# A change to a kernel

A Trainium2 kernel in raw Bass. Each change is traced through the code before it is run; then its result is given, and at the end why.

## The inputs

From the reference program:

~~~python
kernel_name = 'mk_gnn_ffn_d2_gnn_r8_9b8a14'
~~~

The reference program's inputs, by name, type and shape:

~~~text
x: float32 [1250, 512]
src: int32 [40000]
dst: int32 [40000]
L0_gnn_Ws_self: float32 [3, 512, 512]
L0_gnn_Ws_neigh: float32 [3, 512, 512]
L0_gnn_bs: float32 [3, 512]
L0_ffn_gate_w: float32 [16, 512]
L0_ffn_expert_bias: float32 [16]
L0_ffn_shared_gate_up: float32 [1024, 512]
L0_ffn_shared_down: float32 [512, 512]
L0_ffn_expert_gate_up: float32 [16, 1024, 512]
L0_ffn_expert_down: float32 [16, 512, 512]
L1_gnn_norm1_g: float32 [512]
L1_gnn_norm1_b: float32 [512]
L1_gnn_norm2_g: float32 [512]
L1_gnn_norm2_b: float32 [512]
L1_gnn_W_conv: float32 [512, 512]
L1_gnn_b_conv: float32 [512]
L1_gnn_Wq: float32 [512, 512]
L1_gnn_Wk: float32 [512, 512]
L1_gnn_Wv: float32 [512, 512]
L1_gnn_Wo: float32 [512, 512]
L1_gnn_proj: float32 [256, 64]
L1_ffn_input_patterns: float32 [256, 512]
L1_ffn_process_input_weights: float32 [1024, 256]
L1_ffn_process_values: float32 [1024, 256]
L1_ffn_output_input_weights: float32 [256, 256]
L1_ffn_output_patterns: float32 [256, 512]
~~~

## The kernel

This version passes the check below. Parts that the changes do not touch are left out, as marked.

~~~python
from contextlib import ExitStack
import concourse.bass as bass
import concourse.mybir as mybir
F32 = mybir.dt.float32
BF16 = mybir.dt.bfloat16
FP16 = mybir.dt.float16
I32 = mybir.dt.int32
U32 = mybir.dt.uint32
ALU = mybir.AluOpType
ACT = mybir.ActivationFunctionType
AX = mybir.AxisListType
N_TOK, D = 1250, 512
TP = 125
NT = N_TOK // TP
KD = D // 128
TOK_CHUNKS = [(0, 418), (418, 416), (834, 416)]
N_EDGES = 40000
ECH = N_EDGES // TP
RUN = 4
RUNS = ECH // RUN
assert RUNS * RUN == ECH
N_GNN = 3
LN_EPS, BN_EPS = 1e-5, 1e-5
N_EXP, TOP_K, D_FF = 16, 3, 512
SLOTS = 128
MIN_BLOCKS = -(-N_TOK * TOP_K // SLOTS)
MAX_BLOCKS = (N_TOK * TOP_K + N_EXP * SLOTS) // SLOTS
HEADS, DH, M_FEAT, N_DENSE = 8, 64, 256, 256
K_EPS = 1e-6
N_IN, N_PROC, D_PV, N_OUT, K_PROC = 256, 1024, 256, 256, 128
REPLACED = -3.0e38
class Lane:
    def __init__(self, sem):
        self.sem, self.steps, self.count, self.seen = sem, [], 0, {}
    def wait(self, *tokens):
        for t in tokens:
            if t is None:
                continue
            if isinstance(t, list):
                self.wait(*t)
                continue
            sem, value = t
            if self.seen.get(id(sem), 0) < value:
                self.seen[id(sem)] = value
                self.steps.append(lambda e, sem=sem, value=value: e.wait_ge(sem, value))
    def do(self, fn, *tokens):
        self.wait(*tokens)
        self.count += 1
        self.steps.append(lambda e: fn(e).then_inc(self.sem, 1))
        return (self.sem, self.count)
    def raw(self, fn, *tokens):
        self.wait(*tokens)
        self.steps.append(fn)
    def split(self, fn, *tokens):
        self.wait(*tokens)
        self.count += 1
        self.steps.append(fn)
        return (self.sem, self.count)
    def run(self, eng):
        for s in self.steps:
            s(eng)
class Landing:
    def __init__(self, sem):
        self.sem, self.total = sem, 0
    def dma(self, lane, out, in_, *tokens):
        lane.wait(*tokens)
        self.total += 16
        lane.steps.append(lambda e: e.dma_start(out, in_).then_inc(self.sem, 16))
        return (self.sem, self.total)
def build(nc, a, upto=9):
    ctx = ExitStack()
    with ctx:
        def sb(name, shape, dt=F32):
            return ctx.enter_context(nc.sbuf_tensor("sb_" + name, shape, dt))[:]
        def sem(name):
            return ctx.enter_context(nc.semaphore(name))
        PE, DVE, SC, POOL = (Lane(sem("done_" + n)) for n in ("pe", "dve", "act", "pool"))
        SP = Lane(sem("done_sp"))
        def landing(name):
            return Landing(sem("ld_" + name))
        x_res = sb("x_res", [TP, NT, D])
        PITCH = TP + TP % 2
        a_reg = sb("a_reg", [128, NT * NT * PITCH])
        half_a = NT * NT * PITCH // 2
        adj = [part.bitcast(BF16).rearrange("p (s t n) -> p s t n", s=NT, t=NT)
               for part in (a_reg[0:TP, 0:half_a], a_reg[0:TP, half_a:])]
        htok = sb("htok", [TP, NT, D])
        hT = sb("hT", [128, KD, N_TOK])
        z_reg = sb("z_reg", [128, NT * D])
        z_part = [part.rearrange("p (t n) -> p t n", n=D)
                  for part in (z_reg[0:TP, 0:NT * D // 2].bitcast(BF16), z_reg[0:TP, NT * D // 2:].bitcast(BF16))]
        w_reg = sb("w_reg", [128, 2, 6 * 1024])
        w_conv = sb("w_conv", [128, KD, D])
        blk = sb("blk", [128, 3584])
        ident = sb("ident", [128, 128])
        inv_deg = sb("inv_deg", [TP, NT])
        deg3 = sb("deg3", [TP, NT, 3])
        stats = sb("stats", [TP, NT, 6])
        mv = sb("mv", [TP, NT, 2])
        rstd = sb("rstd", [TP, NT])
        eps = sb("eps", [128, 1])
        ones_row = sb("ones_row", [1, TP])
        bias_rows = blk[0:1, 0:N_GNN * D].rearrange("p (l d) -> p l d", d=D)
        tmp = blk[0:TP, 1536:2560].rearrange("p (l d) -> p l d", d=D)
        psum = ctx.enter_context(nc.psum_tensor("psum", [128, 8, 512], F32))
        bank_free = [None] * 8
        turn = [0]
        def bank(lo=0, hi=8):
            b = lo + turn[0] % (hi - lo)
            turn[0] += 1
            return b
        def group(out, pairs):
            def fn(e):
                for n, (l, r) in enumerate(pairs):
                    ins = e.matmul(out, l, r, start=(n == 0), stop=(n == len(pairs) - 1))
                return ins
            return fn
        def pipeline(n, *stages):
            for t in range(n + len(stages) - 1):
                for s in reversed(range(len(stages))):
                    if 0 <= t - s < n:
                        stages[s](t - s)
        ld_x = landing("x")
        x_dram = a["x"].rearrange("(t p) d -> p t d", p=TP)
        ld_x.dma(SP, x_res[0:112], x_dram[0:112])
        x_in = ld_x.dma(SP, x_res[112:TP], x_dram[112:TP])
        src_i = z_reg[0:TP, 0:ECH].bitcast(I32)
        dst_i = z_reg[0:TP, ECH:2 * ECH].bitcast(I32)
# ... lines 129 to 136 left out
        o += RUN * 63
        assert o <= NT * D
        spare = htok.rearrange("p t n -> p (t n)")
        w_row = NT * PITCH // 2
        *parts4, lo_junk = (
            spare[:, j * w_row:(j + 1) * w_row].bitcast(BF16).rearrange("p (t n) -> p t n", n=PITCH)[:, :, 0:TP]
            for j in range(5))
        a_parts = [parts4[0:2], parts4[2:4]]
        a_row = spare[:, 5 * w_row:5 * w_row + N_TOK]
        a_row_t = a_row.rearrange("p (t n) -> p t n", n=TP)
        ld_edges = landing("edges")
        ld_edges.dma(SC, src_i, a["src"])
        edges_in = ld_edges.dma(SC, dst_i, a["dst"])
        ld_w0 = landing("w0")
        w_gnn = w_reg.rearrange("p s n -> p (s n)").rearrange("p (m k n) -> p m k n", m=6, k=KD)
        ld_w0.dma(SP, bias_rows[:], a["L0_gnn_bs"])
        w0_in = ld_w0.dma(SP, w_reg.rearrange("p s n -> p (s n)"), a["w_gnn"])
        ld_wc = landing("wc")
        wc_in = ld_wc.dma(SP, w_conv.rearrange("p k n -> p (k n)"), a["L1_gnn_W_conv"])
        sel = sb("sel", [TP, NT, NT], BF16)
        zeros = sb("zeros", [1, 512], BF16)
        ramps = blk[0:NT, 2560:2560 + 2 * RUNS].rearrange("p (a c) -> p a c", a=2)
        t_id0 = POOL.do(lambda e: e.memset(ident, 0.0))
        t_id = POOL.do(lambda e: e.affine_select(out=ident, in_=ident, compare_op=ALU.not_equal, fill=1.0,
                                                 base=0, pattern=[[-1, 128]], channel_multiplier=1), t_id0)
        POOL.do(lambda e: e.iota(node_iota, [[1, N_TOK]], base=0, channel_multiplier=0,
                                 allow_small_or_imprecise_dtypes=True))
        POOL.do(lambda e: e.iota(ramps[:, 0, :], [[1, RUNS]], base=1, channel_multiplier=0,
                                 allow_small_or_imprecise_dtypes=True))
        t_iota = POOL.do(lambda e: e.iota(ramps[:, 1, :], [[-1, RUNS]], base=RUNS, channel_multiplier=0,
                                          allow_small_or_imprecise_dtypes=True))
        ident_b = sb("ident_b", [TP, TP], BF16)
        lo_sum = sb("lo_sum", [TP, NT])
        lo_flag = sb("lo_flag", [1, 1], I32)
        ones_tp = sb("ones_tp", [TP, 1])
        DVE.do(lambda e: e.tensor_copy(ident_b, ident[0:TP, 0:TP]), t_id)
        DVE.do(lambda e: e.memset(ones_tp, 1.0))
        t_c0 = DVE.do(lambda e: e.memset(sel, 0.0))
        sel_flat = sel.rearrange("p a b -> p (a b)")
        DVE.do(lambda e: e.memset(sel_flat[:, 0:NT * NT:NT + 1], 1.0), t_c0)
        DVE.do(lambda e: e.memset(sel_flat[:, NT:NT * NT:NT + 1], -1.0))
        DVE.do(lambda e: e.memset(zeros, 0.0))
        DVE.do(lambda e: e.memset(ones_row, 1.0))
        t_const = DVE.do(lambda e: e.memset(eps, LN_EPS))
        DVE.do(lambda e: e.tensor_copy(src_f, src_i), edges_in)
        t_dst = DVE.do(lambda e: e.tensor_copy(dst_f, dst_i))
        ge = htok[:, 0:4, :].rearrange("p a b -> p (a b)").bitcast(BF16)[:, 0:NT * ECH].rearrange(
            "p (b c) -> p b c", c=ECH)
        for b in range(NT):
            t_ge = DVE.do(lambda e, b=b: e.tensor_scalar(ge[:, b, :], dst_f, float(TP * b), None, ALU.is_ge), t_dst)
        t_cnt = PE.do(group(psum[0:NT, 6, 0:ECH], [(sel[:, b, :], ge[:, b, :]) for b in range(NT)]), t_ge, t_const)
        has = blk[0:NT, 2880:3200].rearrange("p (c a) -> p c a", a=RUN)
        span = blk[0:NT, 3200:3200 + 2 * RUNS].rearrange("p (a c) -> p a c", a=2)
        reach = sb("reach", [NT, 2])
        span_i = sb("span_i", [NT, 2], I32)
        t = DVE.do(lambda e: e.tensor_copy(has.rearrange("p c a -> p (c a)"), psum[0:NT, 6, 0:ECH]), t_cnt)
        bank_free[6] = t
        for j in range(1, RUN):
# ... lines 195 to 204 left out
        def layer_norm(dst, src, ready):
            for i in range(NT):
                t = DVE.do(lambda e, i=i: e.bn_stats(stats[:, i, :], src[:, i, :]), ready[i])
            for i in range(NT):
                t2 = DVE.do(lambda e, i=i: e.bn_aggr(mv[:, i, :], stats[:, i, :]), t)
            t = SC.do(lambda e: e.activation(rstd, mv[:, :, 1], ACT.Sqrt, bias=eps[0:TP, :]), t2, t_const)
            t = DVE.do(lambda e: e.reciprocal(rstd, rstd), t)
            return [DVE.do(lambda e, i=i: e.tensor_scalar(dst[:, i, :], src[:, i, :], mv[:, i, 0:1],
                                                          rstd[:, i:i + 1], ALU.subtract, ALU.mult), t)
                    for i in range(NT)]
        def to_features(src, ready, free=None, relu=False, banks=(0, 8), engines=None):
            out = []
            for i in range(NT):
                out.append(turn_tile(src, i, ready[i], free, relu, banks))
            return out
        def turn_tile(src, i, ready, free, relu, banks=(0, 8), row=None):
            b = bank(*banks)
            row = i if row is None else row
            def fn(e):
                for k in range(KD):
                    ins = e.transpose(psum[:, b, k * TP:(k + 1) * TP], src[:, row, k * 128:(k + 1) * 128],
                                      ident[0:TP, 0:TP])
                return ins
            t = PE.do(fn, ready, bank_free[b], t_id)
            view = psum[:, b, 0:KD * TP].rearrange("p (k n) -> p k n", k=KD)
            dst = hT[:, :, i * TP:(i + 1) * TP]
            if relu:
                t = SC.do(lambda e: e.activation(dst, view, ACT.Relu), t, free)
            else:
                t = SC.do(lambda e: e.copy(dst, view), t, free)
            bank_free[b] = t
            return t
        s_hot, s_used = sem("hot_ready"), sem("hot_used")
        def build_bucket_dve(e, b, state):
            first = e.value_load(span_i[b:b + 1, 0:1], min_val=0, max_val=RUNS - 1)
            number = e.value_load(span_i[b:b + 1, 1:2], min_val=1, max_val=RUNS)
            before = state.get("turns", 0)
            with e.Fori(0, number) as i:
                run = e.bass.s_assert_within(
                    first + i, 0, RUNS - 1,
                    skip_runtime_bounds_check_because="first + number <= RUNS by their computation")
                for j in range(RUN):
                    chunk = run * RUN + j
                    e.wait_ge(s_used, (before + i) * RUN + (j + 1))
                    e.tensor_scalar(hot_dst[j], node_iota[:, b * TP:(b + 1) * TP],
                                    dst_f[:, bass.ds(chunk, 1)], None, ALU.is_equal)
                    e.tensor_scalar(hot_src[j], node_iota, src_f[:, bass.ds(chunk, 1)], None,
                                    ALU.is_equal).then_inc(s_hot, 1)
# ... lines 253 to 277 left out
        def bucket_sum(b):
            pb = 3 * (b % 2)
            DVE.raw(lambda e: build_bucket_dve(e, b, dve_state), t_span, t_iota)
            t = PE.do(lambda e: build_bucket_pe(e, b, pe_state, pb), t_span, t_const,
                      [bank_free[pb + n] for n in range(3)])
            summed[b] = t
# ... lines 284 to 297 left out
        def bucket_turn(b):
            for part in range(2):
                for s0 in range(0, NT, 8):
                    ns = min(8, NT - s0)
                    q = 6 + turn[0] % 2
                    turn[0] += 1
                    out = psum[0:TP, q, :].bitcast(BF16)
                    def fn(e, part=part, s0=s0, ns=ns, out=out):
                        for s in range(ns):
                            ins = e.transpose(out[:, s * PITCH:s * PITCH + TP], a_parts[b % 2][part][:, s0 + s, :], ident_b)
                        return ins
                    t = PE.do(fn, rows[b], bank_free[q], t_const)
                    bank_free[q] = SC.do(lambda e, part=part, s0=s0, ns=ns, out=out: e.copy(
                        adj[part][:, s0:s0 + ns, b, 0:TP],
                        out[:, 0:ns * PITCH].rearrange("p (s n) -> p s n", n=PITCH)[:, :, 0:TP]), t)
            parts_free[b % 2] = t
            adj_done.append(bank_free[q])
        turned = to_features(htok, ln_ready)
        pipeline(NT, bucket_sum, bucket_out, bucket_turn)
        t = DVE.do(lambda e: e.tensor_reduce(inv_deg, deg3, AX.X, ALU.add), adj_done[-1])
        t = DVE.do(lambda e: e.tensor_scalar(inv_deg, inv_deg, 1.0, None, ALU.max), t)
        t_inv = DVE.do(lambda e: e.reciprocal(inv_deg, inv_deg), t)
        t = DVE.do(lambda e: e.tensor_reduce(lo_sum[:, 0:1], lo_sum, AX.X, ALU.add), adj_done[-1])
        t = PE.do(lambda e: e.matmul(psum[0:1, 6, 0:1], lo_sum[:, 0:1], ones_tp, start=True, stop=True), t,
                  bank_free[6])
        t_flag = bank_free[6] = DVE.do(lambda e: e.tensor_scalar(lo_flag, psum[0:1, 6, 0:1], 1.0, None, ALU.min), t)
        big = {}
        def load_flag(e):
            big["flag"] = e.value_load(lo_flag[0:1, 0:1], min_val=0, max_val=1)
        PE.raw(load_flag, t_flag)
        def z_tiles(w, ready, free, third, diff):
            out, diff_free = [], [None, None]
            parts = z_part + [third]
            for i in range(NT):
# ... lines 332 to 334 left out
                d = diff[:, i % 2, :]
                t = SC.do(lambda e, i=i, b=b: e.copy(parts[0][:, i, :], psum[0:TP, b, :]), t, free)
                t = bank_free[b] = DVE.do(lambda e, i=i, b=b, d=d: e.tensor_tensor(
                    d, psum[0:TP, b, :], parts[0][:, i, :], ALU.subtract), t, diff_free[i % 2])
# ... lines 339 to 343 left out
        def neighbours(out, parts, i, *tokens):
            def pairs(adj_parts):
                return [(a_part[:, s, i, 0:TP], z_[:, s, :])
                        for a_part in adj_parts for s in range(NT) for z_ in parts]
            def fn(e):
                with e.If(big["flag"] > 0):
                    group(out, pairs(adj))(e).then_inc(PE.sem, 1)
                with e.Else():
                    group(out, pairs(adj[:1]))(e).then_inc(PE.sem, 1)
            return PE.split(fn, *tokens)
        h_ready, z_free, self_free = turned, adj_done[-1], [None, None]
        PE.wait(w0_in)
        htok_third = htok[:, 5:NT, :].rearrange("p t n -> p (t n)").bitcast(BF16).rearrange("p (t n) -> p t n", n=D)
        for l in range(N_GNN):
            w_self, w_neigh = w_gnn[:, 2 * l], w_gnn[:, 2 * l + 1]
            z_ready, parts = z_tiles(w_neigh, h_ready, z_free, htok_third, htok[:, 3:5, :])
            last = l == N_GNN - 1
            new = {}
            def sums(i):
                bs, bn = bank(), bank()
                t_s = PE.do(group(psum[0:TP, bs, :], [(hT[:, k, i * TP:(i + 1) * TP], w_self[:, k, :])
                                                      for k in range(KD)] + [(ones_row, bias_rows[:, l, :])]),
                            bank_free[bs])
                t_n = neighbours(psum[0:TP, bn, :], parts, i, z_ready, bank_free[bn])
                r = i % 3
                t = SC.do(lambda e: e.copy(tmp[:, i % 2, :], psum[0:TP, bs, :]), t_s, self_free[i % 2])
                bank_free[bs] = t
                t = DVE.do(lambda e: e.scalar_tensor_tensor(htok[:, r, :], psum[0:TP, bn, :], inv_deg[:, i:i + 1],
                                                            tmp[:, i % 2, :], ALU.mult, ALU.add), t, t_n, t_inv,
                           new.get(i - 3))
                bank_free[bn] = self_free[i % 2] = t
                if last:
                    t = DVE.do(lambda e: e.tensor_tensor(x_res[:, i, :], x_res[:, i, :], htok[:, r, :], ALU.add), t)
                new[i] = t
            def turns(i):
                new[i] = turn_tile(htok, i, new[i], None, True, row=i % 3)
            if last:
                pipeline(NT, sums)
            else:
                pipeline(NT, sums, turns)
            h_ready = [new[i] for i in range(NT)]
            z_free = (PE.sem, PE.count)
        x_ready = h_ready
        t_l0 = (PE.sem, PE.count)
        if upto >= 2:
            def expert_views(slot):
                w = w_reg[:, slot, :]
                return (w[:, 0:4096].rearrange("p (k n) -> p k n", k=KD),
                        w[:, 4096:6144].rearrange("p (k n) -> p k n", k=KD))
            ld_slot = [landing("slot0"), landing("slot1")]
            shared_in = ld_slot[1].dma(SP, w_reg[:, 1, :], a["w_shared"], t_l0)
            slot_in = {0: ld_slot[0].dma(SP, w_reg[:, 0, :], a["w_expert"][0], t_l0)}
            gate_w = sb("gate_w", [128, KD, N_EXP])
            bias16 = blk[0:TP, 0:16]
            ld_r = landing("router")
            ld_r.dma(SC, gate_w.rearrange("p k n -> p (k n)"), a["L0_ffn_gate_w"])
            router_in = ld_r.dma(SC, bias16, a["L0_ffn_expert_bias"].partition_broadcast(TP), t_l0)
            ln_ready = layer_norm(htok, x_res, x_ready)
            turned = to_features(htok, ln_ready)
            rows_dram = nc.dram_tensor("rows", [N_TOK, D], F32).ap()
            list_dram = nc.dram_tensor("slot_tokens", [MAX_BLOCKS * SLOTS, 1], I32).ap()
            outs_dram = nc.dram_tensor("slot_outs", [MAX_BLOCKS * SLOTS, D], F32).ap()
            ld_rows = landing("rows")
            r_view = rows_dram.rearrange("(t p) d -> p t d", p=TP)
            ld_rows.dma(SC, r_view[0:112], htok[0:112], ln_ready)
            rows_out = ld_rows.dma(SC, r_view[112:TP], htok[112:TP])
            rt = blk[0:TP, 16:16 + 2400]
            zero_list = blk[:, 2600:2600 + MAX_BLOCKS].bitcast(I32)
            t = DVE.do(lambda e: e.memset(zero_list, 0), t_l0)
            ld_list = landing("list")
            list_zero = ld_list.dma(SC, list_dram.rearrange("(p c) o -> p (c o)", p=128), zero_list, t)
            zero_rows = blk[:, 2660:3172]
            t = DVE.do(lambda e: e.memset(zero_rows, 0.0), t_l0)
            ld_fill = landing("fill")
            spare = MAX_BLOCKS - MIN_BLOCKS
            outs_filled = ld_fill.dma(SC, outs_dram[MIN_BLOCKS * SLOTS:, :].rearrange("(b p) d -> p b d", p=SLOTS),
                                      zero_rows.unsqueeze(1).to_broadcast([128, spare, D]), t)
            def small(n, w=N_EXP * NT):
                return rt[:, n * w:(n + 1) * w]
            def by_tile(v):
                return v.rearrange("p (t n) -> p t n", t=NT)
# ... lines 425 to 436 left out
            before = sb("before", [TP, TP], BF16)
# ... lines 438 to 442 left out
            POOL.do(lambda e: e.iota(exp_iota, [[0, NT], [1, N_EXP]], base=0, channel_multiplier=0,
                                     allow_small_or_imprecise_dtypes=True), t_l0)
            t_tok = POOL.do(lambda e: e.iota(tok_id, [[TP, NT]], base=0, channel_multiplier=1))
            t = POOL.do(lambda e: e.memset(before, 1.0))
# ... lines 447 to 451 left out
            def logits(e):
                for i in range(NT):
                    for k in range(KD):
                        ins = e.matmul(psum[0:TP, lb, i * N_EXP:(i + 1) * N_EXP], hT[:, k, i * TP:(i + 1) * TP],
                                       gate_w[:, k, :], start=(k == 0), stop=(k == KD - 1))
                return ins
# ... lines 458 to 483 left out
            def ranks(e):
                for i in range(NT):
                    for j in range(i + 1):
                        e.matmul(psum[0:TP, rb, i * N_EXP:(i + 1) * N_EXP], before if j == i else ones_b[:, 0:TP],
                                 picked[:, j, :], start=(j == 0), stop=(j == i))
                for j in range(NT):
                    ins = e.matmul(psum[:, rb, 256:256 + N_EXP], ones_b, picked[:, j, :],
                                   start=(j == 0), stop=(j == NT - 1))
                return ins
# ... lines 493 to 512 left out
            for i in range(NT):
                for k in range(TOP_K):
                    POOL.wait(t_slot, t_tok, list_zero)
                    ld_scatter.total += 16
                    POOL.steps.append(lambda e, i=i, k=k: e.indirect_dma_start(
                        list_dram, bass.IndirectOffsetOnAxis(ap=slot_i[:, k, i:i + 1], axis=0),
                        tok_id[:, i:i + 1], None).then_inc(ld_scatter.sem, 16))
            list_out = (ld_scatter.sem, ld_scatter.total)
            w_gu, w_dn = expert_views(1)
            hid_s = z_reg[:, 0:KD * N_TOK].rearrange("p (k n) -> p k n", k=KD)
            sil = sb("sil", [128, 2, 418])
# ... lines 524 to 526 left out
            def shared_up(n):
                c, f = steps[n]
                o, w = TOK_CHUNKS[c]
                bg, bu = bank(), bank()
                t_g = PE.do(group(psum[:, bg, 0:w], [(w_gu[:, k, f * 128:(f + 1) * 128], hT[:, k, o:o + w])
                                                     for k in range(KD)]), turned, shared_in, bank_free[bg])
                t_u = PE.do(group(psum[:, bu, 0:w], [(w_gu[:, k, D_FF + f * 128:D_FF + (f + 1) * 128],
                                                      hT[:, k, o:o + w]) for k in range(KD)]), bank_free[bu])
                t = SC.do(lambda e: e.activation(sil[:, n % 2, 0:w], psum[:, bg, 0:w], ACT.Silu), t_g, sil_free[n % 2])
# ... lines 536 to 543 left out
            for i in range(NT):
                b = bank()
                t = PE.do(group(psum[0:TP, b, :], [(hid_s[:, k, i * TP:(i + 1) * TP], w_dn[:, k, :])
                                                   for k in range(KD)]), hid_ready[-1], bank_free[b])
                bank_free[b] = DVE.do(lambda e, i=i, b=b: e.tensor_tensor(
                    x_res[:, i, :], x_res[:, i, :], psum[0:TP, b, :], ALU.add), t)
                x_ready.append(bank_free[b])
            t_shared = (PE.sem, PE.count)
            xg = blk[:, 0:512]
            xgT = blk[:, 512:1024].rearrange("p (k n) -> p k n", k=KD)
            hid = blk[:, 1024:1536]
            hidT = blk[:, 1536:2048].rearrange("p (k n) -> p k n", k=KD)
            silg = blk[:, 2048:2560].rearrange("p (h n) -> p h n", h=2)
            y_blk = blk[:, 2560:3072]
            idx = blk[:, 3072:3073].bitcast(I32)
            s_idx, s_row, s_out = sem("idx_in"), sem("rows_in"), sem("block_out")
            s_xt, s_xe, s_gu, s_hid, s_ht, s_he, s_dn, s_y = (sem(n) for n in (
                "x_turned", "x_copied", "gate_up", "hidden", "hid_turned", "hid_copied", "down", "y_ready"))
            HF = D_FF // 2
            def row_of(e, g):
                return e.bass.s_assert_within(
                    g, 0, MAX_BLOCKS - 1,
                    skip_runtime_bounds_check_because="the experts' blocks are at most MAX_BLOCKS in all") * SLOTS
            def loops(e, body, before_expert=None, after_expert=None):
                done = 0
                for x in range(N_EXP):
                    if before_expert:
                        before_expert(e, x)
                    number = e.value_load(n_blk_i[0:1, x:x + 1], min_val=1, max_val=10)
                    with e.Fori(0, number) as i:
                        body(e, x, done + i)
                    done = e.snap(done + number)
                    if after_expert:
                        after_expert(e, x)
                return done
            s_pass = sem("gather_may_go")
            def pool_blocks(e):
                total = e.value_load(n_blk_i[0:1, N_EXP:N_EXP + 1], min_val=N_EXP, max_val=MAX_BLOCKS)
                with e.Fori(0, total) as g:
                    e.wait_ge(s_xt, g + 1)
                    e.dma_start(idx, list_dram[bass.ds(row_of(e, g), SLOTS), :]).then_inc(s_idx, 16)
                    e.wait_ge(s_idx, g * 16 + 16)
                    e.sem_inc(s_pass, 1)
                    e.indirect_dma_start(xg, None, rows_dram,
                                         bass.IndirectOffsetOnAxis(ap=idx, axis=0)).then_inc(s_row, 16)
            POOL.raw(pool_blocks, t_nblk, list_out, rows_out, t_rank, t_shared, outs_filled, list_zero)
            def pe_block(e, x, g):
                w_gu, w_dn = expert_views(x % 2)
                e.wait_ge(s_row, g * 16 + 16)
                for k in range(KD):
                    ins = e.transpose(psum[:, 0, k * 128:(k + 1) * 128], xg[:, k * 128:(k + 1) * 128], ident)
                ins.then_inc(s_xt, 1)
                e.wait_ge(s_xe, g + 1)
                e.wait_ge(s_hid, g * 2 + 2)
                for h in range(2):
                    for part in range(2):
                        for k in range(KD):
                            c = part * D_FF + h * HF
                            ins = e.matmul(psum[:, 1 + h, part * HF:(part + 1) * HF], xgT[:, k, :],
                                           w_gu[:, k, c:c + HF], start=(k == 0), stop=(k == KD - 1))
                    ins.then_inc(s_gu, 1)
                for h in range(2):
                    e.wait_ge(s_hid, g * 2 + h + 3)
                    if h == 0:
                        e.wait_ge(s_he, g * 2 + 2)
                    for k in range(2):
                        ins = e.transpose(psum[:, 3 + h, k * 128:(k + 1) * 128],
                                          hid[:, h * HF + k * 128:h * HF + (k + 1) * 128], ident)
                    ins.then_inc(s_ht, 1)
                e.wait_ge(s_y, g + 1)
                for k in range(KD):
                    if k % 2 == 0:
                        e.wait_ge(s_he, g * 2 + k // 2 + 3)
                    ins = e.matmul(psum[:, 5, :], hidT[:, k, :], w_dn[:, k, :], start=(k == 0), stop=(k == KD - 1))
                ins.then_inc(s_dn, 1)
            def act_block(e, x, g):
                e.wait_ge(s_xt, g + 2)
                e.copy(xgT.rearrange("p k n -> p (k n)"), psum[:, 0, :]).then_inc(s_xe, 1)
                for h in range(2):
                    e.wait_ge(s_gu, g * 2 + h + 1)
                    e.activation(silg[:, h, :], psum[:, 1 + h, 0:HF], ACT.Silu).then_inc(s_sil, 1)
                e.wait_ge(s_dn, g + 1)
                e.wait_ge(s_out, g * 16 + 16)
                e.copy(y_blk, psum[:, 5, :]).then_inc(s_y, 1)
            s_sil = sem("silu")
            def dve_block(e, x, g):
                for h in range(2):
                    e.wait_ge(s_sil, g * 2 + h + 1)
                    e.tensor_tensor(hid[:, h * HF:(h + 1) * HF], silg[:, h, :], psum[:, 1 + h, HF:2 * HF],
                                    ALU.mult).then_inc(s_hid, 1)
                for h in range(2):
                    e.wait_ge(s_ht, g * 2 + h + 1)
                    e.tensor_copy(hidT[:, 2 * h:2 * h + 2, :].rearrange("p k n -> p (k n)"),
                                  psum[:, 3 + h, 0:256]).then_inc(s_he, 1)
            def sp_block(e, x, g):
                e.wait_ge(s_y, g + 2)
                e.dma_start(outs_dram[bass.ds(row_of(e, g), SLOTS), :], y_blk).then_inc(s_out, 16)
            PE.wait(bank_free, t_nblk)
            s_exp = sem("expert_done")
            def weights_ready(e, x):
                e.wait_ge(ld_slot[x % 2].sem, slot_need[x])
            slot_need = {0: 16}
            for x in range(1, N_EXP):
                slot_need[x] = slot_need.get(x - 2, 16) + 16 if x > 1 else 32
            def load_next(e, x):
                if x + 1 < N_EXP:
                    if x >= 1:
                        e.wait_ge(s_exp, x)
                    e.dma_start(w_reg[:, (x + 1) % 2, :], a["w_expert"][x + 1]).then_inc(
                        ld_slot[(x + 1) % 2].sem, 16)
            def pe_all(e):
                done = 0
                for x in range(N_EXP):
                    weights_ready(e, x)
                    number = e.value_load(n_blk_i[0:1, x:x + 1], min_val=1, max_val=10)
                    with e.Fori(0, number) as i:
                        pe_block(e, x, done + i)
                    done = e.snap(done + number)
                    ins = e.matmul(psum[0:1, 6, 0:2], ident[:, 0:1], ident[:, 0:2], start=True, stop=True)
                    ins.then_inc(s_exp, 1)
                return e.matmul(psum[0:1, 6, 0:2], ident[:, 0:1], ident[:, 0:2], start=True, stop=True)
            t_pe_moe = PE.do(pe_all)
            SC.raw(lambda e: loops(e, act_block), t_nblk, t_shared, bank_free, outs_filled)
            DVE.raw(lambda e: loops(e, dve_block), t_nblk, t_shared, bank_free)
            SP.wait(t_nblk, t_shared, outs_filled)
            def sp_all(e):
                for s, n in ((s_xt, 1), (s_hid, 2), (s_he, 2), (s_y, 1), (s_out, 16)):
                    e.sem_inc(s, n)
                g = loops(e, sp_block, load_next)
                e.wait_ge(s_out, g * 16 + 16)
                return e.sem_inc(stored, 1)
            stored = sem("blocks_stored")
            SP.raw(sp_all)
            for ld, x in ((ld_slot[0], N_EXP - 2), (ld_slot[1], N_EXP - 1)):
                ld.total = slot_need[x]
            t_stored = (stored, 1)
            ring = z_reg[0:TP, :].rearrange("p (r n) -> p r n", n=D)
            RING = NT
            ld_take = [landing(f"take{r}") for r in range(RING)]
            ring_free = [t_shared] * RING
            for i in range(NT):
                for k in range(TOP_K):
                    r = (i * TOP_K + k) % RING
                    POOL.wait(t_stored, ring_free[r])
                    ld_take[r].total += 16
                    POOL.steps.append(lambda e, i=i, k=k, r=r: e.indirect_dma_start(
                        ring[:, r, :], None, outs_dram,
                        bass.IndirectOffsetOnAxis(ap=slot_i[:, k, i:i + 1], axis=0)).then_inc(ld_take[r].sem, 16))
                    x_ready[i] = ring_free[r] = DVE.do(lambda e, i=i, k=k, r=r: e.scalar_tensor_tensor(
                        x_res[:, i, :], ring[:, r, :], gating[:, i, k:k + 1], x_res[:, i, :], ALU.mult, ALU.add),
                        (ld_take[r].sem, ld_take[r].total), x_ready[i], t_gate)
            bank_free[:] = [t_pe_moe] * 8
        if upto >= 3:
            ld_a, ld_b, ld_c = landing("qkv"), landing("slot_b"), landing("norms")
            experts_over = t_pe_moe
            qkv_in = ld_a.dma(SP, w_reg[:, 0, :], a["w_qkv"], (s_exp, N_EXP - 1))
            wb_in = ld_b.dma(SP, w_reg[:, 1, :], a["w_last"], experts_over)
            w_q, w_k, w_v = (w_reg[:, 0, n * 2048:(n + 1) * 2048].rearrange("p (k n) -> p k n", k=KD) for n in range(3))
            w_o = w_reg[:, 1, 0:2048].rearrange("p (k n) -> p k n", k=KD)
            rows3 = blk[0:TP, 0:1536].rearrange("p (m d) -> p m d", d=D)
            attn = blk[:, 1536:2560].rearrange("p (t d) -> p t d", d=D)
            projT = blk[:, 2560:2816]
            kv = blk[:, 2816:3076].rearrange("p (r m d) -> p r m d", r=2, m=2)
            mean_w = blk[0:TP, 3076:3201]
            half = blk[:, 3201:3202]
            s3 = blk[:, 3202:3500]
            blk_over = [x_ready[-1], t_stored, (POOL.sem, POOL.count), t_pe_moe]
            for n, name in enumerate(("L1_gnn_b_conv", "L1_gnn_norm2_g", "L1_gnn_norm2_b")):
                ld_c.dma(SP, rows3[:, n, :], a[name].partition_broadcast(TP), blk_over)
            n1 = sb("n1", [128, 2, KD])
            ld_c.dma(SP, n1[:, 0, :], a["L1_gnn_norm1_g"])
            ld_c.dma(SP, n1[:, 1, :], a["L1_gnn_norm1_b"])
            for h in range(2):
                norms_in = ld_c.dma(SP, projT[h * 64:h * 64 + 64, :], a["projT"])
            DVE.do(lambda e: e.memset(mean_w, 1.0 / N_TOK), blk_over)
            t_half = DVE.do(lambda e: e.memset(half, 0.5))
# ... lines 720 to 734 left out
                    def fn(e, w=w, f2=f2, b=b):
                        for f in range(2):
                            for k in range(KD):
                                c = (f2 * 2 + f) * 128
                                ins = e.matmul(psum[:, b, f * 256:(f + 1) * 256], w[:, k, c:c + 128], hT[:, k, 0:N_DENSE],
                                               start=(k == 0), stop=(k == KD - 1))
                        return ins
# ... lines 742 to 760 left out
            def diags(e):
                for odd in range(2):
                    rows = slice(64 * odd, 64 * odd + 64)
                    for n in range(2):
                        for s in range(2):
                            for f in range(KD):
                                c = (n * 2 + s) * KD + f
                                ins = e.matmul(psum[:, db[odd], c:c + 1], sq[n][rows, f, s * 128:(s + 1) * 128],
                                               half[rows, :], start=True, stop=True)
                return ins
# ... lines 771 to 775 left out
            def features(n, h, b):
                rows = slice(64 * (h % 2), 64 * (h % 2) + 64)
                def fn(e):
                    for s in range(2):
                        ins = e.matmul(psum[:, b, s * 256:(s + 1) * 256], qk[n][rows, h // 2, s * 128:(s + 1) * 128],
                                       projT[rows, :], start=True, stop=True)
                    return ins
                return PE.do(fn, t_qk, norms_in, bank_free[b])
# ... lines 784 to 833 left out
                def fn_kv(e):
                    for m in range(2):
                        for s in range(2):
                            ins = e.matmul(psum[:, b, m * 65:(m + 1) * 65], kf[:, r, s, m * 128:(m + 1) * 128],
                                           v_ext[:, s, h, :], start=(s == 0), stop=(s == 1))
                    return ins
# ... lines 840 to 844 left out
                def fn_t(e):
                    for m in range(2):
                        for s in range(2):
                            ins = e.transpose(psum[:, bt, m * 256 + s * 128:m * 256 + (s + 1) * 128],
                                              qf[:, r, s, m * 128:(m + 1) * 128], ident)
                    return ins
# ... lines 851 to 854 left out
                def fn_o(e):
                    for s in range(2):
                        for m in range(2):
                            ins = e.matmul(psum[:, bo, s * 65:(s + 1) * 65], qfT[:, m, s * 128:(s + 1) * 128],
                                           kv[:, r, m, :], start=(m == 0), stop=(m == 1))
                    return ins
# ... lines 861 to 872 left out
                def fn(e, s=s, b=b):
                    for k in range(KD):
                        ins = e.transpose(psum[:, b, k * 128:(k + 1) * 128], attn[:, s, k * 128:(k + 1) * 128], ident)
                    return ins
# ... lines 877 to 920 left out
            def token_mean(src, ready):
                b = bank()
                t = None
                for i in range(NT):
                    t = PE.do(lambda e, i=i: e.matmul(psum[0:TP, b, :], mean_w, src(i), start=(i == 0),
                                                      stop=(i == NT - 1)), ready[i], bank_free[b])
                return b, t
# ... lines 928 to 948 left out
        if upto >= 4:
# ... lines 950 to 993 left out
            GUESS = 1.17 / (N_PROC * 0.39894)
            AIM = K_PROC - 8
            SLOPE = 1.17 * N_PROC * 0.2059
            def process(i):
                me = it[i]
                for h in range(2):
                    b = bank()
                    t = PE.do(group(psum[0:TP, b, :], [(actsT[:, k, i * TP:(i + 1) * TP],
                                                        w_pi[:, k, h * 512:(h + 1) * 512]) for k in range(2)]),
                              t_ia, bank_free[b])
                    bank_free[b] = me["acts"] = SC.do(lambda e, b=b, h=h: e.activation(
                        acts[:, i, h * 512:(h + 1) * 512], psum[0:TP, b, :], ACT.Gelu,
                        accum_out=act_sum[:, i, h:h + 1]), t, adj_over, t_blk3)
                me["max"] = DVE.do(lambda e: e.tensor_reduce(x_max[:, i:i + 1], acts[:, i, :], AX.X, ALU.max),
                                   me["acts"])
            for i in range(NT):
                process(i)
            BY_ACT = NT // 2
# ... lines 1012 to 1081 left out
            def values(i):
                me, q = it[i], i % 2
                for g in range(2):
                    b = bank()
                    def fn(e, g=g, b=b):
                        for k in range(4):
                            c = (4 * g + k) * 128
                            ins = e.transpose(psum[:, b, k * TP:(k + 1) * TP], wexp[:, q, c:c + 128], ident[0:TP, 0:TP])
                        return ins
                    me["turned"] = t = PE.do(fn, me["weights"], bank_free[b])
                    t_w = bank_free[b] = SC.do(lambda e, g=g, b=b: e.copy(
                        wT[:, q, 4 * g:4 * g + 4, :], psum[:, b, 0:4 * TP].rearrange("p (k n) -> p k n", k=4)), t,
                        it[i - 2]["aggp"] if i >= 2 else None)
                b = bank()
                me["aggp"] = PE.do(group(psum[0:TP, b, 0:D_PV], [(wT[:, q, k, :], w_pv[:, k, :]) for k in range(8)]),
# ... lines 1097 to 1100 left out
                def fn_t(e, b=b):
                    for k in range(2):
                        ins = e.transpose(psum[:, b, k * TP:(k + 1) * TP], agg[:, q, k * 128:(k + 1) * 128],
                                          ident[0:TP, 0:TP])
                    return ins
                t = PE.do(fn_t, me["agg"], bank_free[b])
                t = bank_free[b] = SC.do(lambda e, b=b: e.copy(
                    aggT[:, q], psum[:, b, 0:2 * TP].rearrange("p (k n) -> p k n", k=2)), t)
                b = bank()
                def fn_o(e, b=b):
                    for f in range(2):
                        for k in range(2):
                            ins = e.matmul(psum[:, b, f * TP:(f + 1) * TP], w_oi_r[:, k, f * 128:(f + 1) * 128],
                                           aggT[:, q, k, :], start=(k == 0), stop=(k == 1))
                    return ins
# ... lines 1116 to 1124 left out
            def finish(i):
                b = it[i]["bank"]
                t = bank_free[b] = DVE.do(lambda e: e.tensor_tensor(x_res[:, i, :], x_res[:, i, :], psum[0:TP, b, :],
                                                                    ALU.add), it[i]["out"])
                ld_out.dma(SP, o_dram[i], x_res[:, i, :], t)
            pipeline(NT, choose, weigh, values, finish)
            SP.wait((ld_out.sem, ld_out.total))
        else:
            ld_out = landing("out")
            o_dram = a["out"].rearrange("(t p) d -> p t d", p=TP)
            SP.wait(x_ready)
            ld_out.dma(SP, o_dram[0:112], x_res[0:112])
            SP.wait(ld_out.dma(SP, o_dram[112:TP], x_res[112:TP]))
        block = ctx.enter_context(nc.Block())
        block.sync(SP.run)
        block.gpsimd(POOL.run)
        block.scalar(SC.run)
        block.vector(DVE.run)
        block.tensor(PE.run)
def by_blocks(w):
    import numpy as np
    k = w.shape[0] // 128
    return np.ascontiguousarray(w.reshape(k, 128, -1).transpose(1, 0, 2)).reshape(128, -1)
def host_arrays(inputs):
    import numpy as np
    g = {k: np.asarray(v) for k, v in inputs.items()}
    out = {"x": g["x"], "L0_gnn_bs": g["L0_gnn_bs"].reshape(1, N_GNN, D)}
    for n in ("src", "dst"):
        out[n] = np.ascontiguousarray(g[n].reshape(ECH, TP).T)
    out["w_gnn"] = np.concatenate([by_blocks(g[n][l]) for l in range(N_GNN)
                                   for n in ("L0_gnn_Ws_self", "L0_gnn_Ws_neigh")], axis=1)
    out["w_shared"] = np.concatenate([by_blocks(g["L0_ffn_shared_gate_up"].T), by_blocks(g["L0_ffn_shared_down"].T)],
                                     axis=1)
    out["w_expert"] = np.stack([np.concatenate([by_blocks(gu.T), by_blocks(dn.T)], axis=1)
                                for gu, dn in zip(g["L0_ffn_expert_gate_up"], g["L0_ffn_expert_down"])])
    out["L0_ffn_gate_w"] = by_blocks(g["L0_ffn_gate_w"].T)
    out["L0_ffn_expert_bias"] = g["L0_ffn_expert_bias"]
    out["w_qkv"] = np.concatenate([by_blocks(g[n]) for n in ("L1_gnn_Wq", "L1_gnn_Wk", "L1_gnn_Wv")], axis=1)
    out["w_last"] = np.concatenate([by_blocks(w) for w in (
        g["L1_gnn_Wo"], g["L1_ffn_process_input_weights"].T, g["L1_ffn_input_patterns"].T,
        g["L1_ffn_output_patterns"])], axis=1)
    out["w_values"] = by_blocks(g["L1_ffn_process_values"])
    out["w_oi"] = by_blocks(g["L1_ffn_output_input_weights"].T)
    out["projT"] = np.ascontiguousarray(g["L1_gnn_proj"].T)
    for n in ("L1_gnn_norm1_g", "L1_gnn_norm1_b"):
        out[n] = np.ascontiguousarray(g[n].reshape(KD, 128).T)
    for n in ("L1_gnn_b_conv", "L1_gnn_norm2_g", "L1_gnn_norm2_b"):
        out[n] = g[n]
    out["L1_gnn_W_conv"] = by_blocks(g["L1_gnn_W_conv"])
    return out
def kernel(**inputs):
    import numpy as np
    import concourse.bacc as bacc
    from concourse.bass_utils import run_bass_kernel_spmd
    nc = bacc.Bacc("TRN2", target_bir_lowering=False, num_devices=1)
    arrays = host_arrays(inputs)
    aps = {n: nc.dram_tensor(n, list(v.shape), mybir.dt.from_np(v.dtype), kind="ExternalInput").ap()
           for n, v in arrays.items()}
    aps["out"] = nc.dram_tensor("out", [N_TOK, D], F32, kind="ExternalOutput").ap()
    build(nc, aps)
    r = run_bass_kernel_spmd(nc, [arrays], core_ids=[0])
    return np.asarray(r.results[0]["out"])
~~~

## The check

Each version is built for the chip and then run in the instruction-level simulator with its race detector on. The run must end, and the outputs must be finite and agree with the reference within bounds. A version can fail by a data race, a semaphore race, a deadlock, NaN or inf, wrong values, a read of memory that it has not written, or a refusal by the build. The simulator fills memory that was never written with NaN and refuses most reads of bytes that still belong to an earlier tile.

## Change 1, to the kernel above

~~~diff
--- before.py
+++ after.py
@@ -99,8 +99,7 @@
         mv = sb("mv", [TP, NT, 2])
         rstd = sb("rstd", [TP, NT])
         eps = sb("eps", [128, 1])
-        ones_row = sb("ones_row", [1, TP])
-        bias_rows = blk[0:1, 0:N_GNN * D].rearrange("p (l d) -> p l d", d=D)
+        bias_rows = blk[0:TP, 0:N_GNN * D].rearrange("p (l d) -> p l d", d=D)
         tmp = blk[0:TP, 1536:2560].rearrange("p (l d) -> p l d", d=D)
         psum = ctx.enter_context(nc.psum_tensor("psum", [128, 8, 512], F32))
         bank_free = [None] * 8
@@ -149,7 +148,7 @@
         edges_in = ld_edges.dma(SC, dst_i, a["dst"])
         ld_w0 = landing("w0")
         w_gnn = w_reg.rearrange("p s n -> p (s n)").rearrange("p (m k n) -> p m k n", m=6, k=KD)
-        ld_w0.dma(SP, bias_rows[:], a["L0_gnn_bs"])
+        ld_w0.dma(SP, blk[0:TP, 0:N_GNN * D], a["L0_gnn_bs"].partition_broadcast(TP))
         w0_in = ld_w0.dma(SP, w_reg.rearrange("p s n -> p (s n)"), a["w_gnn"])
         ld_wc = landing("wc")
         wc_in = ld_wc.dma(SP, w_conv.rearrange("p k n -> p (k n)"), a["L1_gnn_W_conv"])
@@ -176,7 +175,6 @@
         DVE.do(lambda e: e.memset(sel_flat[:, 0:NT * NT:NT + 1], 1.0), t_c0)
         DVE.do(lambda e: e.memset(sel_flat[:, NT:NT * NT:NT + 1], -1.0))
         DVE.do(lambda e: e.memset(zeros, 0.0))
-        DVE.do(lambda e: e.memset(ones_row, 1.0))
         t_const = DVE.do(lambda e: e.memset(eps, LN_EPS))
         DVE.do(lambda e: e.tensor_copy(src_f, src_i), edges_in)
         t_dst = DVE.do(lambda e: e.tensor_copy(dst_f, dst_i))
@@ -362,11 +360,12 @@
             def sums(i):
                 bs, bn = bank(), bank()
                 t_s = PE.do(group(psum[0:TP, bs, :], [(hT[:, k, i * TP:(i + 1) * TP], w_self[:, k, :])
-                                                      for k in range(KD)] + [(ones_row, bias_rows[:, l, :])]),
+                                                      for k in range(KD)]),
                             bank_free[bs])
                 t_n = neighbours(psum[0:TP, bn, :], parts, i, z_ready, bank_free[bn])
                 r = i % 3
-                t = SC.do(lambda e: e.copy(tmp[:, i % 2, :], psum[0:TP, bs, :]), t_s, self_free[i % 2])
+                t = DVE.do(lambda e, l=l: e.tensor_tensor(tmp[:, i % 2, :], psum[0:TP, bs, :], bias_rows[:, l, :], ALU.add),
+                           t_s, w0_in, self_free[i % 2])
                 bank_free[bs] = t
                 t = DVE.do(lambda e: e.scalar_tensor_tensor(htok[:, r, :], psum[0:TP, bn, :], inv_deg[:, i:i + 1],
                                                             tmp[:, i % 2, :], ALU.mult, ALU.add), t, t_n, t_inv,
@@ -380,11 +379,11 @@
             if last:
                 pipeline(NT, sums)
             else:
-                pipeline(NT, sums, turns)
+                pipeline(NT, sums, lambda i: None, turns)
             h_ready = [new[i] for i in range(NT)]
             z_free = (PE.sem, PE.count)
         x_ready = h_ready
-        t_l0 = (PE.sem, PE.count)
+        t_l0 = [(PE.sem, PE.count), (DVE.sem, DVE.count)]
         if upto >= 2:
             def expert_views(slot):
                 w = w_reg[:, slot, :]
@@ -581,50 +580,67 @@
                 total = e.value_load(n_blk_i[0:1, N_EXP:N_EXP + 1], min_val=N_EXP, max_val=MAX_BLOCKS)
                 with e.Fori(0, total) as g:
                     e.wait_ge(s_xt, g + 1)
-                    e.dma_start(idx, list_dram[bass.ds(row_of(e, g), SLOTS), :]).then_inc(s_idx, 16)
+                    gather(e, g)
+                e.wait_ge(s_xt, total + 1)
+                e.sem_inc(s_pass, 1)
+                gather(e, total, 0)
+            def gather(e, g, block=None):
+                if True:
+                    e.dma_start(idx, list_dram[bass.ds(row_of(e, g), SLOTS), :] if block is None else list_dram[0:SLOTS, :]).then_inc(s_idx, 16)
                     e.wait_ge(s_idx, g * 16 + 16)
                     e.sem_inc(s_pass, 1)
                     e.indirect_dma_start(xg, None, rows_dram,
                                          bass.IndirectOffsetOnAxis(ap=idx, axis=0)).then_inc(s_row, 16)
             POOL.raw(pool_blocks, t_nblk, list_out, rows_out, t_rank, t_shared, outs_filled, list_zero)
-            def pe_block(e, x, g):
-                w_gu, w_dn = expert_views(x % 2)
+            def turn_rows(e, g):
                 e.wait_ge(s_row, g * 16 + 16)
                 for k in range(KD):
                     ins = e.transpose(psum[:, 0, k * 128:(k + 1) * 128], xg[:, k * 128:(k + 1) * 128], ident)
                 ins.then_inc(s_xt, 1)
+            def turn_hidden(e, g, h):
+                e.wait_ge(s_hid, g * 2 + h + 3)
+                if h == 0:
+                    e.wait_ge(s_he, g * 2 + 2)
+                for k in range(2):
+                    ins = e.transpose(psum[:, 3 + h, k * 128:(k + 1) * 128],
+                                      hid[:, h * HF + k * 128:h * HF + (k + 1) * 128], ident)
+                ins.then_inc(s_ht, 1)
+            def pe_block(e, x, g):
+                w_gu, w_dn = expert_views(x % 2)
                 e.wait_ge(s_xe, g + 1)
                 e.wait_ge(s_hid, g * 2 + 2)
                 for h in range(2):
                     for part in range(2):
+                        if h == 1 and part == 1:
+                            turn_hidden(e, g, 0)
                         for k in range(KD):
                             c = part * D_FF + h * HF
                             ins = e.matmul(psum[:, 1 + h, part * HF:(part + 1) * HF], xgT[:, k, :],
                                            w_gu[:, k, c:c + HF], start=(k == 0), stop=(k == KD - 1))
                     ins.then_inc(s_gu, 1)
-                for h in range(2):
-                    e.wait_ge(s_hid, g * 2 + h + 3)
-                    if h == 0:
-                        e.wait_ge(s_he, g * 2 + 2)
-                    for k in range(2):
-                        ins = e.transpose(psum[:, 3 + h, k * 128:(k + 1) * 128],
-                                          hid[:, h * HF + k * 128:h * HF + (k + 1) * 128], ident)
-                    ins.then_inc(s_ht, 1)
                 e.wait_ge(s_y, g + 1)
                 for k in range(KD):
+                    if k == 2:
+                        turn_hidden(e, g, 1)
+                        turn_rows(e, g + 1)
                     if k % 2 == 0:
                         e.wait_ge(s_he, g * 2 + k // 2 + 3)
                     ins = e.matmul(psum[:, 5, :], hidT[:, k, :], w_dn[:, k, :], start=(k == 0), stop=(k == KD - 1))
                 ins.then_inc(s_dn, 1)
-            def act_block(e, x, g):
+            def copy_rows(e, g):
                 e.wait_ge(s_xt, g + 2)
                 e.copy(xgT.rearrange("p k n -> p (k n)"), psum[:, 0, :]).then_inc(s_xe, 1)
+            def act_block(e, x, g):
                 for h in range(2):
                     e.wait_ge(s_gu, g * 2 + h + 1)
                     e.activation(silg[:, h, :], psum[:, 1 + h, 0:HF], ACT.Silu).then_inc(s_sil, 1)
+                copy_rows(e, g + 1)
                 e.wait_ge(s_dn, g + 1)
                 e.wait_ge(s_out, g * 16 + 16)
                 e.copy(y_blk, psum[:, 5, :]).then_inc(s_y, 1)
+            def act_all(e):
+                copy_rows(e, 0)
+                loops(e, act_block)
             s_sil = sem("silu")
             def dve_block(e, x, g):
                 for h in range(2):
@@ -653,6 +669,7 @@
                         ld_slot[(x + 1) % 2].sem, 16)
             def pe_all(e):
                 done = 0
+                turn_rows(e, 0)
                 for x in range(N_EXP):
                     weights_ready(e, x)
                     number = e.value_load(n_blk_i[0:1, x:x + 1], min_val=1, max_val=10)
@@ -663,7 +680,7 @@
                     ins.then_inc(s_exp, 1)
                 return e.matmul(psum[0:1, 6, 0:2], ident[:, 0:1], ident[:, 0:2], start=True, stop=True)
             t_pe_moe = PE.do(pe_all)
-            SC.raw(lambda e: loops(e, act_block), t_nblk, t_shared, bank_free, outs_filled)
+            SC.raw(act_all, t_nblk, t_shared, bank_free, outs_filled)
             DVE.raw(lambda e: loops(e, dve_block), t_nblk, t_shared, bank_free)
             SP.wait(t_nblk, t_shared, outs_filled)
             def sp_all(e):
@@ -1148,7 +1165,7 @@
 def host_arrays(inputs):
     import numpy as np
     g = {k: np.asarray(v) for k, v in inputs.items()}
-    out = {"x": g["x"], "L0_gnn_bs": g["L0_gnn_bs"].reshape(1, N_GNN, D)}
+    out = {"x": g["x"], "L0_gnn_bs": g["L0_gnn_bs"].reshape(-1)}
     for n in ("src", "dst"):
         out[n] = np.ascontiguousarray(g[n].reshape(ECH, TP).T)
     out["w_gnn"] = np.concatenate([by_blocks(g[n][l]) for l in range(N_GNN)
~~~

### Trace

1. The hunks in diff order:
   - `ones_row` goes; `bias_rows` becomes `blk[0:TP, 0:1536]`, 125 partitions.
   - The bias DMA fills those partitions by `partition_broadcast`; the `ones_row` memset goes.
   - `sums`: the bias matmul leaves the `bs` group, and the SC copy into `tmp` becomes a DVE add of bias.
   - `pipeline(NT, sums, lambda i: None, turns)` delays turns by one step; `t_l0` becomes a list with a DVE token.
   - Pool: `gather` is split out, and one extra gather runs at `g = total`.
   - PE: `turn_rows`, `turn_hidden` and a reordered `pe_block` (banks 0 to 5, `s_xt`, `s_ht`, `s_gu`); ACT: `copy_rows`, `act_all`; `pe_all` starts with `turn_rows(e, 0)`.
   - The host passes `L0_gnn_bs` flat, 1536 values.

2. Bias data. The source is flat, so the broadcast gives [125, 1536], the same use as `a["L0_ffn_expert_bias"].partition_broadcast(TP)`. Are the rows written before the first read? Two DMAs share `ld_w0`; `w0_in` has value 32, which needs all 16 of each. The new add waits on `w0_in`. Other printed uses of `blk` in the graph phase begin at column 1536 (`tmp`, `ramps`, `has`, `span`). Closed on the printed lines.

3. Operands of the add: `psum[0:TP, bs, :]` and SBUF `bias_rows[:, l, :]`, output SBUF fp32. The Trainium skill's PSUM page allows VectorE at most one tensor input from PSUM, and this has one. `l=l` freezes the layer; `i` and `bs` are locals of `sums`. The group of four matmuls sets `stop` at its new last pair.

4. `tmp` reuse. Add i writes `tmp[:, i % 2]`; `self_free[i % 2]` is the token of the `scalar_tensor_tensor` at i-2, its last reader. The following `scalar_tensor_tensor` waits on `t`, the add's own DVE token, so the read after write is covered by a semaphore. `bank_free[bs] = t` frees the bank only after the DVE read.

5. The delayed pipeline. Does `htok` with three rows still suffice? `pipeline` runs stages in reverse: at step 3, `turns(1)`, then `sums(3)`. Row 0 is rewritten by `sums(3)`, waiting on `new.get(0)`. `turns(0)` was traced at step 2, so `new[0]` is already the ACT token after the transpose. At step 9: `turns(7)`, then `sums(9)` waits `new[6]`, set by `turns(6)` at step 8. Steps 10 and 11 drain `turns(8)` and `turns(9)`. Three rows are enough. In the last layer no turn exists and `new[i-3]` is the DVE residual add, which is the last reader.

6. Banks in the steady state are three per step, reused after eight takes: `bs` of step t follows `bn` of step t-3, `bn` follows the turn of t-2, the turn follows `bs` of t-3. All these releases come from earlier work, so PE never waits on itself. DVE at `sums(i)` waits for `turns(i-3)`, which PE has before `sums(i)`. No cycle.

7. `hT` hazard: ACT writes `hT` tile i after the PE transpose of `turns(i)`, which is queued behind the `sums(i)` matmuls that read the tile. The Trainium skill's TensorE page states that matmuls complete in program order, so the token covers them.

8. `t_l0`. `Lane.wait` unpacks lists, and `dma` passes tokens to it. The router DMA writes `bias16` over columns 0:16 of `bias_rows`; its readers are now on DVE, and `(DVE.sem, DVE.count)` covers all three layers' adds. DVE's own memset of `zero_list` waits on it too, and so does the Pool iota. Closed.

9. Pool. Initial `s_xt` is 1 from SP. At g = 0 the wait is 1; at g = 1 it is 2, given by `turn_rows(0)`, which itself waited `s_row >= 16`. Thus `idx` and `xg` are free. Take total = 35 as an example: after the loop the wait is `s_xt >= 36`, met by `turn_rows(34)` issued in block 33. The extra gather uses `s_idx >= 576`, reached by the 36th index DMA, and gives `s_row` 576. It reads `list_dram[0:SLOTS]`, valid rows. The conditional never evaluates `row_of(total)`.

10. PE block g. `turn_rows(g+1)` waits `s_row >= (g+1)*16+16`; for g = 34 that is 576, exactly the extra gather. It overwrites bank 0, last read by `copy_rows(g)`; `s_xe >= g+1` at block start closes this. The first block: `turn_rows(0)` before the loop, ACT `copy_rows(0)` waits `s_xt >= 2` and gives `s_xe` 1.

11. `turn_hidden(g, 0)` sits between the two parts of h = 1. For g = 0 it needs `s_hid >= 3`: SP's 2 plus the DVE product of h = 0, which needs Silu 0, which needs `s_gu >= 1`, already incremented after h = 0. Bank 3 is free by `s_he >= 2g+2`. The split falls between complete groups in bank 2; the second `start=True` clears bits but not part 0's data, per the PSUM page. `ins` in `turn_hidden` is local, so `s_gu` rides on the right matmul.

12. Down group: k = 0 waits `s_he >= 2g+3`. DVE must first do product 1, needing `s_gu >= 2g+2`, already issued. At k = 2 PE issues `turn_hidden(g, 1)` (wait 2g+4, product 1) into bank 4 and `turn_rows(g+1)` into bank 0. Bank 5 stays untouched, so its accumulation continues. Then `s_he >= 2g+4` follows from DVE's copy of bank 4. No cycle.

13. ACT order: two Silus, `copy_rows(g+1)`, then `s_dn`. Does `xgT` get overwritten early? The second Silu waited `s_gu >= 2g+2`, on the last matmul reading `xgT`. `copy_rows(g+1)` waits `s_xt >= g+3`, given by `turn_rows(g+1)` inside block g before its final matmuls, not after. PE's `s_y >= g+1` needs only the previous block's y copy. No deadlock. `hidT` is rewritten only after the next block's transpose, behind the down matmuls on PE.

14. Tail. The dummy `copy_rows(total)` reads bank 0 and writes `blk[:, 512:1024]`. Can later `rows3` DMAs race with it? They wait `t_stored`, whose last store waits for the y copy queued after that copy on the strict FIFO ACT. The dummy gather is covered by `t_pe_moe`. `bank_free` is only `t_pe_moe`, which does not name the ACT read of bank 0; final `x_ready` tokens depend on `t_stored` through the takes, but the first later PE writer lies in lines left out, as do any other uses of `ones_row`. Neither shows a fault in print.

15. The initial SP increments still precede PE's first `s_xt` increment, since Pool's first wait needs SP's 1 before any gather. Each counter then has one steady producer.

16. Forecast: no fault follows from the printed lines. The riskiest access is the extra row turn and copy at the end, closed by the extra gather's counts and by `t_stored`. The version is expected to pass.

Verdict before the run: it passes the check (chance of passing: 86 in 100).

### Result

The version passed the check.

## Why change 1 passed

A near version failed with a data race:

~~~text
RaceCondition: Single-core race (core 0)
WRITE(sb_blk) without proper synchronization with prior op READ(sb_blk) which is DVE instruction #909, but this WRITE is only synchronized with DVE instructions through #898.
Prior Instruction I-4370 : DVE TensorTensor wait:S[done_pe]>=171 out=[dt.float32@sb_blk_set+2048:[[3584, 125], [1, 512]]] in=[dt.float32@psum_set+3072:[[4096, 125], [1, 512]], dt.float32@sb_blk_set+1024:[[3584, 125], [1, 512]]] op=AluOpType.add  update:S[done_dve]++1
Current Instruction I-918 :  PL Iota wait:S[done_pe]>=172 out=[dt.float32@sb_blk_set+1136:[[3584, 125], [1, 160]]] pattern=[[0, 10], [1, 16]] base=0 channel_multiplier=0  update:S[done_pool]++1
~~~

From that version to this one:

~~~diff
--- before.py
+++ after.py
@@ -100,5 +100,4 @@
         rstd = sb("rstd", [TP, NT])
         eps = sb("eps", [128, 1])
-        ones_row = sb("ones_row", [1, TP])
         bias_rows = blk[0:TP, 0:N_GNN * D].rearrange("p (l d) -> p l d", d=D)
         tmp = blk[0:TP, 1536:2560].rearrange("p (l d) -> p l d", d=D)
@@ -177,5 +176,4 @@
         DVE.do(lambda e: e.memset(sel_flat[:, NT:NT * NT:NT + 1], -1.0))
         DVE.do(lambda e: e.memset(zeros, 0.0))
-        DVE.do(lambda e: e.memset(ones_row, 1.0))
         t_const = DVE.do(lambda e: e.memset(eps, LN_EPS))
         DVE.do(lambda e: e.tensor_copy(src_f, src_i), edges_in)
@@ -367,5 +365,5 @@
                 t_n = neighbours(psum[0:TP, bn, :], parts, i, z_ready, bank_free[bn])
                 r = i % 3
-                t = DVE.do(lambda e: e.tensor_tensor(tmp[:, i % 2, :], psum[0:TP, bs, :], bias_rows[:, l, :], ALU.add),
+                t = DVE.do(lambda e, l=l: e.tensor_tensor(tmp[:, i % 2, :], psum[0:TP, bs, :], bias_rows[:, l, :], ALU.add),
                            t_s, w0_in, self_free[i % 2])
                 bank_free[bs] = t
@@ -386,5 +384,5 @@
             z_free = (PE.sem, PE.count)
         x_ready = h_ready
-        t_l0 = (PE.sem, PE.count)
+        t_l0 = [(PE.sem, PE.count), (DVE.sem, DVE.count)]
         if upto >= 2:
             def expert_views(slot):
@@ -585,4 +583,5 @@
                     gather(e, g)
                 e.wait_ge(s_xt, total + 1)
+                e.sem_inc(s_pass, 1)
                 gather(e, total, 0)
             def gather(e, g, block=None):
~~~

The easiest place to break is the end of the graph phase. The change moves the last read of `bias_rows` from a PE matmul to a DVE add, while phase two reuses those columns of `blk` behind `t_l0`. While PE read the bias, `(PE.sem, PE.count)` covered it. Now only `t_l0 = [(PE.sem, PE.count), (DVE.sem, DVE.count)]` covers it, and `Lane.wait` unpacks that list.

The near version kept `t_l0 = (PE.sem, PE.count)`. Its message names DVE #909, an add waiting for `done_pe` 171 that reads columns 1024 to 1535, which is `bias_rows` row 2. The Pool iota waits for `done_pe` 172 and writes columns 1136 to 1295. PE 172, likely the `neighbours` sum of tile 9, does not wait for that add, and the iota was synchronised with DVE only through #898. The rule, from the message: a write must be ordered after an earlier read of the same bytes.

The diff has two other behavioural differences, and neither was run alone. The missing `l=l` would make the stored lambdas read the final `l`, 2, in every layer, which is a values fault where the layers' biases differ. The added `e.sem_inc(s_pass, 1)` before the last gather raises a semaphore that no printed line waits on, and the message does not involve it.

The reordered expert loop holds by its counts: with 35 blocks, the extra gather brings `s_row` to 576, the value `turn_rows(e, 35)` waits for.

On a chip. No chip run of this version is shown, and a pass in the simulator leaves that open.

The trace in hindsight. The forecast was right. Step 8 decided it: it sees that the readers "are now on DVE", that the DVE count covers all adds and that the Pool iota waits on it. Step 3 rightly closes `l=l`.

Step 15 overreaches: "The initial SP increments still precede PE's first `s_xt` increment". Pool's first wait proves that for `s_xt` alone, one of five; `s_hid`, `s_he`, `s_y` and `s_out` are guarded by their own later waits.

Step 16 ranks the final row turn as riskiest; the near version's run points to `t_l0` instead.

Step 14's doubts, on the first later PE writer of bank 0 and on other uses of `ones_row`, rested on left-out lines. The pass settles both for the simulator.

To carry over. When the last reader of a buffer moves to another engine, as the bias add moved from PE to DVE, check that every token that lets the bytes be reused includes the new engine's count or comes from work that waited for that read.
